# Finer first-tile stores for the pair-product kernel: a new split of the output into stores, their packing into the four `prod` slots, and the counts that tie VectorE, SP and ScalarE together

A Trainium2 kernel in raw Bass, reviewed for correctness before it was run.

## The reference

~~~python
import numpy as np
import jax
import jax.numpy as jnp
def _softmax(x, axis=-1):
    return jax.nn.softmax(x, axis=axis)
def _gelu(x):
    return jax.nn.gelu(x, approximate=True)
def _silu(x):
    return jax.nn.silu(x)
def _sigmoid(x):
    return jax.nn.sigmoid(x)
def _layernorm(x, axis=-1, eps=1e-05):
    m = jnp.mean(x, axis=axis, keepdims=True)
    v = jnp.var(x, axis=axis, keepdims=True)
    return (x - m) / jnp.sqrt(v + eps)
def _scatter_add(tgt, idx, src, axis=0):
    return tgt.at[idx].add(src)
def _segment_sum(src, seg, n):
    return jax.ops.segment_sum(src, seg, n)
kernel_name = 'mk_rec_standalone_d1_rec_r8_3e2244'
def setup_inputs(seed: int=0):
    np.random.seed(seed)
    _w = jnp.asarray
    def _rec_inputs():
        import jax
        import jax.numpy as jnp
        _rk = jax.random.key(seed)
        r_x = -0.000123307 + 1.00004 * jax.random.normal(jax.random.fold_in(_rk, 1), (512, 40, 128), jnp.float32)
        return r_x
    r_x = _rec_inputs()
    def _L0_rec_setup():
        import jax, jax.numpy as jnp
        import numpy as np
        NUM_FIELDS = 40
        EMB_DIM = 128
        BATCH = 256
        key = jax.random.key(seed)
        kx, kw = jax.random.split(key)
        x = jax.random.normal(kx, (BATCH, NUM_FIELDS, EMB_DIM), dtype=jnp.float32)
        W = jax.random.normal(kw, (EMB_DIM, EMB_DIM), dtype=jnp.float32) * np.float32(np.sqrt(1.0 / EMB_DIM))
        return {'x': x, 'W': W}
    _L0_rec_all = _L0_rec_setup()
    _L0_rec_in = {k: v for k, v in _L0_rec_all.items() if k in ('W',)}
    del _L0_rec_all
    return {'r_x': r_x, 'L0_rec_W': _L0_rec_in['W']}
def reference(r_x, L0_rec_W):
    import jax
    import jax.numpy as jnp
    def _L0_rec_ref(x, W):
        import jax, jax.numpy as jnp
        import numpy as np
        NUM_FIELDS = 40
        EMB_DIM = 128
        BATCH = 256
        vid = jnp.einsum('bfd,de->bfe', x, W)
        ii, jj = jnp.triu_indices(x.shape[1], k=1)
        return x[:, ii, :] * vid[:, jj, :]
    y = _L0_rec_ref(r_x, L0_rec_W)
    return y
_drawn_inputs = setup_inputs
def setup_inputs(seed=0):
    import zlib
    import numpy as np
    out = dict(_drawn_inputs(seed))
    spreads = {}
    factors = {}
    for name, (base, spread) in spreads.items():
        noise = np.random.default_rng([zlib.crc32(name.encode()), seed]).standard_normal(out[name].shape)
        drawn = base * np.exp(spread * noise) if base else spread * noise
        out[name] = jnp.asarray(drawn.astype(out[name].dtype))
    for name, factor in factors.items():
        out[name] = (out[name] * factor).astype(out[name].dtype)
    return out
~~~

## The kernel before

This version passed the check below.

~~~python
from contextlib import ExitStack
import concourse.bass as bass
from concourse import mybir
F32 = mybir.dt.float32
ALU = mybir.AluOpType
ACT = mybir.ActivationFunctionType
def pair_products_kernel(nc: bass.Bass, x: bass.AP, w: bass.AP, out: bass.AP):
    B, F, D = x.shape
    P = nc.NUM_PARTITIONS
    PAIRS = F * (F - 1) // 2
    TILES = B // P
    assert D == P and B % P == 0 and out.shape[1] == PAIRS
    GF = 512 // D
    GROUPS = F // GF
    GW = GF * D
    BUFS = 2
    assert F % GF == 0
    CP = F - 1
    CHUNKS = PAIRS // CP
    SLOTS = 4
    CW = CP * D
    assert PAIRS % CP == 0 and CHUNKS % SLOTS == 0
    PIECES = [(0, 0), (0, 1), (0, 3), (0, 6), (1, 0)]
    def cut_runs(step):
        runs, pair = [], 0
        for i in range(F - 1):
            j = i + 1
            while j < F:
                n = min(F - j, CP - pair % CP)
                if i == 0:
                    n = min(n, step - j % step)
                runs.append((pair // CP, pair % CP, i, j, n))
                pair += n
                j += n
        return runs
    x_tiles = x.rearrange("(t p) f d -> t p (f d)", p=P)
    out_tiles = out.rearrange("(t p) c d -> t p (c d)", p=P)
    with ExitStack() as ctx:
        def sb(name, shape):
            return ctx.enter_context(nc.sbuf_tensor(name, shape, F32))
        def psum(name, shape):
            return ctx.enter_context(nc.psum_tensor(name, shape, F32))
        def sem(name):
            return ctx.enter_context(nc.semaphore(name))
        xs = sb("xs", [P, 2 * F * D])
        vid = sb("vid", [P, 2 * F * D])
        prod = sb("prod", [P, SLOTS * CW])
        w_sb = sb("w_sb", [D, D])
        ident = sb("ident", [P, P])
        xT = sb("xT", [D, BUFS * GW])
        xT_ps = psum("xT_ps", [D, BUFS * GW])
        vid_ps = psum("vid_ps", [P, BUFS * GW])
        x_landed = {(half, k): sem(f"x_landed{half}_{k}") for half, k in PIECES}
        w_landed = sem("w_landed")
        ident_zeroed = sem("ident_zeroed")
        ident_ready = sem("ident_ready")
        transposed = sem("transposed")
        xT_ready = sem("xT_ready")
        projected = sem("projected")
        vid_ready = sem("vid_ready")
        chunk_ready = sem("chunk_ready")
        slot_stored = [sem(f"slot_stored{s}") for s in range(SLOTS)]
        block = ctx.enter_context(nc.Block())
        @block.gpsimd
        def _(pool):
            nc.gpsimd.memset(ident[:, :], 0.0).then_inc(ident_zeroed, 1)
            pool.wait_ge(ident_zeroed, 1)
            nc.gpsimd.affine_select(out=ident[:, :], in_=ident[:, :], compare_op=ALU.not_equal, fill=1.0,
                                    base=0, pattern=[[-1, P]], channel_multiplier=1).then_inc(ident_ready, 1)
        @block.tensor
        def _(pe):
            def transpose(g, g_half):
                buf = g_half % BUFS * GW
                for f in range(0, GW, D):
                    last = nc.tensor.transpose(xT_ps[:, buf + f:buf + f + D],
                                               xs[:, g_half * GW + f:g_half * GW + f + D], ident[:, :])
                last.then_inc(transposed, 1)
            def project(g, g_half):
                pe.wait_ge(xT_ready, g + 1)
                buf = g_half % BUFS * GW
                for f in range(0, GW, D):
                    last = nc.tensor.matmul(vid_ps[:, buf + f:buf + f + D], xT[:, buf + f:buf + f + D],
                                            w_sb[:, :], start=True, stop=True)
                last.then_inc(projected, 1)
            pe.wait_ge(ident_ready, 1)
            pe.wait_ge(w_landed, 16)
            with pe.Fori(0, TILES // 2) as u:
                for half in range(2):
                    g0 = (2 * u + half) * GROUPS
                    for k in range(GROUPS):
                        if (half, k) in x_landed:
                            pe.wait_ge(x_landed[half, k], 16 * (u + 1))
                        transpose(g0 + k, half * GROUPS + k)
                        if k > 0:
                            project(g0 + k - 1, half * GROUPS + k - 1)
                    project(g0 + GROUPS - 1, half * GROUPS + GROUPS - 1)
        @block.scalar
        def _(act):
            def load(t):
                for half, k in x_landed:
                    if half == t % 2:
                        end = min([c for h, c in x_landed if h == half and c > k] + [GROUPS])
                        act.dma_start(xs[:, (half * GROUPS + k) * GW:(half * GROUPS + end) * GW],
                                      x_tiles[t, :, k * GW:end * GW]).then_inc(x_landed[half, k], 16)
            def copy_xT(g):
                act.wait_ge(transposed, g + 1)
                buf = g % BUFS * GW
                nc.scalar.copy(xT[:, bass.ds(buf, GW)], xT_ps[:, bass.ds(buf, GW)]).then_inc(xT_ready, 1)
            def copy_vid(g):
                act.wait_ge(projected, g + 1)
                nc.scalar.copy(vid[:, bass.ds(g % (2 * GROUPS) * GW, GW)],
                               vid_ps[:, bass.ds(g % BUFS * GW, GW)]).then_inc(vid_ready, 1)
            load(0)
            load(1)
            for t in range(TILES):
                if t >= 2:
                    act.wait_ge(chunk_ready, (t - 1) * CHUNKS)
                    load(t)
                copy_xT(t * GROUPS)
                with act.Fori(t * GROUPS, (t + 1) * GROUPS - 1) as g:
                    copy_xT(g + 1)
                    copy_vid(g)
                copy_vid((t + 1) * GROUPS - 1)
        @block.vector
        def _(dve):
            def multiply_tile(t, runs):
                half = t % 2 * (F * D)
                for chunk, at, i, j, n in runs:
                    slot = chunk % SLOTS
                    used = t * (CHUNKS // SLOTS) + chunk // SLOTS
                    if at == 0 and not (isinstance(used, int) and used == 0):
                        dve.wait_ge(slot_stored[slot], 16 * used)
                    if i == 0:
                        dve.wait_ge(vid_ready, t * GROUPS + -(-(j + n) // GF))
                    lo = slot * CW + at * D
                    o = prod[:, lo:lo + n * D].rearrange("p (n d) -> p n d", d=D)
                    xi = xs[:, bass.ds(half + i * D, D)].unsqueeze(1).to_broadcast([P, n, D])
                    vj = vid[:, bass.ds(half + j * D, n * D)].rearrange("p (n d) -> p n d", d=D)
                    made = nc.vector.tensor_tensor(out=o, in0=xi, in1=vj, op=ALU.mult)
                    if at + n == CP:
                        made.then_inc(chunk_ready, 1)
            multiply_tile(0, cut_runs(2 * GF))
            with dve.Fori(1, TILES) as t:
                multiply_tile(t, cut_runs(F))
        @block.sync
        def _(sp):
            sp.dma_start(w_sb[:, :], w).then_inc(w_landed, 16)
            with sp.Fori(0, TILES) as t:
                for chunk in range(CHUNKS):
                    slot = chunk % SLOTS
                    sp.wait_ge(chunk_ready, t * CHUNKS + chunk + 1)
                    sp.dma_start(out_tiles[bass.ds(t, 1), :, chunk * CW:(chunk + 1) * CW],
                                 prod[:, slot * CW:(slot + 1) * CW]).then_inc(slot_stored[slot], 16)
            for stored in slot_stored:
                sp.wait_ge(stored, 16 * TILES * CHUNKS // SLOTS)
    return nc
def kernel(**inputs):
    import numpy as _np
    import concourse.bacc as _bacc
    from concourse import mybir as _mybir
    from concourse.bass_utils import run_bass_kernel_spmd as _run
    nc = _bacc.Bacc("TRN2", target_bir_lowering=False, num_devices=1)
    x = _np.ascontiguousarray(inputs["r_x"])
    w = _np.ascontiguousarray(inputs["L0_rec_W"])
    b, f, d = x.shape
    arrays = {"x_dram": x, "w_dram": w}
    args = [nc.dram_tensor(name, a.shape, _mybir.dt.from_np(a.dtype), kind="ExternalInput").ap()
            for name, a in arrays.items()]
    out = nc.dram_tensor("out_dram", (b, f * (f - 1) // 2, d), _mybir.dt.float32, kind="ExternalOutput").ap()
    pair_products_kernel(nc, *args, out)
    r = _run(nc, [arrays], core_ids=[0])
    return r.results[0]["out_dram"]
~~~

## The change

The kernel should begin storing products of the first batch tile before all of that tile's `vid` is ready. Tile 0 is therefore cut into pairs among the first 16 fields, then the rest of those rows, then the remaining rows in order. The small stores are packed several to a `prod` slot, each with its own DMA. Later tiles keep 20 equal stores of 39 pairs, continuing the slot rotation where tile 0 stopped.

~~~diff
--- before.py
+++ after.py
@@ -20,20 +20,44 @@
     SLOTS = 4
     CW = CP * D
     assert PAIRS % CP == 0 and CHUNKS % SLOTS == 0
     PIECES = [(0, 0), (0, 1), (0, 3), (0, 6), (1, 0)]
-    def cut_runs(step):
-        runs, pair = [], 0
-        for i in range(F - 1):
+    def first_pair(i, j):
+        return i * F - i * (i + 1) // 2 + j - i - 1
+    def rows_from(first_i):
+        stores, room = [], 0
+        for i in range(first_i, F - 1):
             j = i + 1
             while j < F:
-                n = min(F - j, CP - pair % CP)
-                if i == 0:
-                    n = min(n, step - j % step)
-                runs.append((pair // CP, pair % CP, i, j, n))
-                pair += n
+                if room == 0:
+                    stores.append([])
+                    room = CP
+                n = min(F - j, room)
+                stores[-1].append((i, j, n))
                 j += n
-        return runs
+                room -= n
+        return stores
+    NEAR = 4 * GF
+    first_stores = ([[(i, i + 1, NEAR - 1 - i)] for i in range(NEAR - 1)]
+                    + [[(i, NEAR, F - NEAR)] for i in range(NEAR - 1)]
+                    + rows_from(NEAR - 1))
+    later_stores = rows_from(0)
+    assert len(later_stores) == CHUNKS
+    first_places, stores_of_slot, fill, at = [], [0] * SLOTS, 0, 0
+    for store in first_stores:
+        n = sum(n for _, _, n in store)
+        if at + n > CP:
+            fill, at = fill + 1, 0
+        if at == 0:
+            stored_before = stores_of_slot[fill % SLOTS]
+        first_places.append((fill % SLOTS, at, stored_before))
+        stores_of_slot[fill % SLOTS] += 1
+        at += n
+    first_fills = fill + 1
+    def places(t):
+        for c in range(CHUNKS):
+            slot = (first_fills + c) % SLOTS
+            yield slot, 0, stores_of_slot[slot] + (t - 1) * (CHUNKS // SLOTS) + c // SLOTS
     x_tiles = x.rearrange("(t p) f d -> t p (f d)", p=P)
     out_tiles = out.rearrange("(t p) c d -> t p (c d)", p=P)
     with ExitStack() as ctx:
         def sb(name, shape):
@@ -57,9 +81,9 @@
         transposed = sem("transposed")
         xT_ready = sem("xT_ready")
         projected = sem("projected")
         vid_ready = sem("vid_ready")
-        chunk_ready = sem("chunk_ready")
+        store_ready = sem("store_ready")
         slot_stored = [sem(f"slot_stored{s}") for s in range(SLOTS)]
         block = ctx.enter_context(nc.Block())
         @block.gpsimd
         def _(pool):
@@ -113,47 +137,58 @@
             load(0)
             load(1)
             for t in range(TILES):
                 if t >= 2:
-                    act.wait_ge(chunk_ready, (t - 1) * CHUNKS)
+                    act.wait_ge(store_ready, len(first_stores) + (t - 2) * CHUNKS)
                     load(t)
                 copy_xT(t * GROUPS)
                 with act.Fori(t * GROUPS, (t + 1) * GROUPS - 1) as g:
                     copy_xT(g + 1)
                     copy_vid(g)
                 copy_vid((t + 1) * GROUPS - 1)
         @block.vector
         def _(dve):
-            def multiply_tile(t, runs):
+            def multiply(t, store, slot, at):
                 half = t % 2 * (F * D)
-                for chunk, at, i, j, n in runs:
-                    slot = chunk % SLOTS
-                    used = t * (CHUNKS // SLOTS) + chunk // SLOTS
-                    if at == 0 and not (isinstance(used, int) and used == 0):
-                        dve.wait_ge(slot_stored[slot], 16 * used)
-                    if i == 0:
-                        dve.wait_ge(vid_ready, t * GROUPS + -(-(j + n) // GF))
-                    lo = slot * CW + at * D
-                    o = prod[:, lo:lo + n * D].rearrange("p (n d) -> p n d", d=D)
+                lo = slot * CW + at * D
+                for i, j, n in store:
                     xi = xs[:, bass.ds(half + i * D, D)].unsqueeze(1).to_broadcast([P, n, D])
                     vj = vid[:, bass.ds(half + j * D, n * D)].rearrange("p (n d) -> p n d", d=D)
+                    o = prod[:, lo:lo + n * D].rearrange("p (n d) -> p n d", d=D)
                     made = nc.vector.tensor_tensor(out=o, in0=xi, in1=vj, op=ALU.mult)
-                    if at + n == CP:
-                        made.then_inc(chunk_ready, 1)
-            multiply_tile(0, cut_runs(2 * GF))
+                    lo += n * D
+                made.then_inc(store_ready, 1)
+            seen = 0
+            for store, (slot, at, stored_before) in zip(first_stores, first_places):
+                need = -(-max(j + n for _, j, n in store) // GF)
+                if need > seen:
+                    dve.wait_ge(vid_ready, need)
+                    seen = need
+                if at == 0 and stored_before > 0:
+                    dve.wait_ge(slot_stored[slot], 16 * stored_before)
+                multiply(0, store, slot, at)
             with dve.Fori(1, TILES) as t:
-                multiply_tile(t, cut_runs(F))
+                dve.wait_ge(vid_ready, (t + 1) * GROUPS)
+                for store, (slot, at, stored_before) in zip(later_stores, places(t)):
+                    dve.wait_ge(slot_stored[slot], 16 * stored_before)
+                    multiply(t, store, slot, at)
         @block.sync
         def _(sp):
+            def put(t, store, slot, at):
+                lo = first_pair(*store[0][:2])
+                n = sum(n for _, _, n in store)
+                sp.dma_start(out_tiles[bass.ds(t, 1), :, lo * D:(lo + n) * D],
+                             prod[:, slot * CW + at * D:slot * CW + (at + n) * D]).then_inc(slot_stored[slot], 16)
             sp.dma_start(w_sb[:, :], w).then_inc(w_landed, 16)
-            with sp.Fori(0, TILES) as t:
-                for chunk in range(CHUNKS):
-                    slot = chunk % SLOTS
-                    sp.wait_ge(chunk_ready, t * CHUNKS + chunk + 1)
-                    sp.dma_start(out_tiles[bass.ds(t, 1), :, chunk * CW:(chunk + 1) * CW],
-                                 prod[:, slot * CW:(slot + 1) * CW]).then_inc(slot_stored[slot], 16)
-            for stored in slot_stored:
-                sp.wait_ge(stored, 16 * TILES * CHUNKS // SLOTS)
+            for s, (store, (slot, at, _)) in enumerate(zip(first_stores, first_places)):
+                sp.wait_ge(store_ready, s + 1)
+                put(0, store, slot, at)
+            with sp.Fori(1, TILES) as t:
+                for c, (store, (slot, at, _)) in enumerate(zip(later_stores, places(t))):
+                    sp.wait_ge(store_ready, len(first_stores) + (t - 1) * CHUNKS + c + 1)
+                    put(t, store, slot, at)
+            for slot, _, stored in list(places(TILES))[:SLOTS]:
+                sp.wait_ge(slot_stored[slot], 16 * stored)
     return nc
 def kernel(**inputs):
     import numpy as _np
     import concourse.bacc as _bacc
~~~

## The check

The check is the build for the chip, then a run in the instruction-level simulator with its race detector on. The run must end, and the outputs must be finite and agree with the reference within bounds. The ways it can end:

A. it passes
B. a data race: two accesses to the same memory (SBUF, PSUM or DRAM) that nothing orders, a PSUM bank conflict among them
C. a semaphore race: a wait that different increments can meet, or an increment or clear that is not ordered with a wait and can change what the wait sees
D. deadlock or hang: instructions wait on each other for ever, whether the build finds the cycle, the simulator stops, or the run times out
E. NaN or inf turns up in an output or on the way
F. wrong values: finite, but they differ from the reference by more than the check allows
G. a read of memory that was never written or still holds another tile's data, or an access out of bounds
H. the build refuses the kernel: no space, an operand or instruction that the hardware rules do not allow, or a check of the builder such as low-precision accumulation
I. the chip stops the program with an error

## The review, before the run

The sizes are `F=40`, `D=128`, `TILES=4`, `GF=4`, `GROUPS=10`, `CP=39`, `CHUNKS=20`, `SLOTS=4` and `NEAR=16`.

**Coverage of the output.** The near stores hold 15+14+...+1 = 120 pairs. The 15 stores `(i, NEAR, F - NEAR)` hold 24 each, which is 360. `rows_from(15)` holds 300 as seven stores of 39 and one of 27. The sum is 780 in 38 stores.

`first_pair(0,1)=0`, `first_pair(0,16)=15`, `first_pair(1,2)=39` and `first_pair(2,4)=78`, so each store starts at the right column. Every store is contiguous in pair order, so one DMA per store is right. `rows_from(0)` gives exactly 20 stores.

**Packing into `prod`.** The fills are 15+14, then 13+12+11, then 10+9+8+7, then 6+5+4+3+2+1. Fifteen fills of 24 follow, then seven of 39 and one of 27. None exceeds 39, and `first_fills` is 27. The final `stores_of_slot` is 8, 9, 10, 11, which sums to 38. Regions within one fill are disjoint, so VectorE may write one part while a DMA reads another.

**Slot reuse (`slot_stored`).** This place deserves the least trust, because several DMAs on one semaphore can now be in flight. The Trainium skill's page on DMA warns that an intermediate count does not say which transfer landed.

Every wait here asks for the full total. `stored_before` is taken only at `at == 0`, and it counts every earlier store of that slot. The next increment of that semaphore comes from a store that follows this fill's own `store_ready`. Fill 4, for example, waits for 32 after exactly two stores from slot 0. A later store cannot fill in the count.

Tile 1 begins at fill 27, slot `(27+0)%4 = 3`, and waits for 16·11. At `c=4` it waits for 16·12. Each later tile adds five stores per slot, matching `(t - 1) * (CHUNKS // SLOTS)`. The final waits use `places(4)`: 8+15, 9+15, 10+15 and 11+15 stores, which are the exact totals.

**`store_ready`.** VectorE increments it once per store, on the last multiply: 38 in tile 0, then 20 per tile. SP waits `s + 1`, then `len(first_stores) + (t - 1) * CHUNKS + c + 1`, in the same order as VectorE. Raising it on the last multiply of an in-order engine is the pattern of the earlier version.

**Reuse of `xs` and `vid`.** ScalarE waits `len(first_stores) + (t - 2) * CHUNKS`, which is 38 at t=2 and 58 at t=3. That is the end of tile t-2 on VectorE, the last reader of that half. Both `load(t)` and the later `copy_vid` follow this wait.

**Reads of `vid` and `xs`.** Near stores need ceil(16/4)=4 groups and the others need 10. The `seen` guard drops only repeated waits. Fields i ≤ 14 of `xs` lie in groups 0 to 3, whose landing is implied by `vid_ready >= 4` through the PE and ScalarE chain. Later tiles wait `(t + 1) * GROUPS`.

**Deadlock.** ScalarE first waits on `store_ready` at t=2, when all of tiles 0 and 1 has been projected and copied. VectorE then needs only SP's stores, and SP needs only earlier VectorE work. No cycle exists.

**PE and PSUM.** That pipeline is untouched: transposes and projections still alternate over two banks per buffer, with the same waits.

**Build.** SBUF use is about 163 KiB per partition, as before. Operands with n=1 already occurred in the old last row. `bass.ds(0, 1)` on `out_tiles` keeps the shape that the dynamic slice had. An integer plus a loop expression is new, but a product in that order and a subtraction were already used. The smallest store moves 512 B per partition.

**Numerics.** The same fp32 products are formed from the same operands. No byte of `prod` is stored before it is written, because SP waits for each store's `store_ready` and store widths equal the summed run widths.

Chances: A 0.89, B 0.02, C 0.03, D 0.01, E 0.005, F 0.015, G 0.005, H 0.02, I 0.005.

Forecast: A

## The result

The version passed the check.

## Why

The run with the race detector passed. No variant with a part left out is shown, so the reasons below come from counting the printed lines. The slips described are not run.

**Several stores on one slot semaphore.** Slot 0 first holds a fill of 15 + 14 pairs, sent as two DMAs that may both be in flight on `slot_stored[0]`. Fill 4 reuses the slot. Its wait comes from `stored_before = stores_of_slot[fill % SLOTS]`, which counts stores rather than fills and is 2 there. `dve.wait_ge(slot_stored[slot], 16 * stored_before)` therefore asks for 32, all that the two DMAs can give. No third DMA can help reach it, because SP issues the next store of slot 0 only after VectorE has written fill 4.

A count of one per fill would ask for 16. Increments from either DMA could meet that while the second still reads pairs 15 to 28 of the slot. Fill 4 writes pairs 0 to 23, so pairs 15 to 23 would collide.

**The hand-over to later tiles.** Tile 0 leaves totals of 8, 9, 10 and 11. Each later tile puts exactly five stores in every slot, so `stores_of_slot[slot] + (t - 1) * (CHUNKS // SLOTS) + c // SLOTS` is the number already issued on that slot. The last waits ask for 23, 24, 25 and 26 stores. These sum to 98, which is 38 + 3 × 20. The offset `first_fills + c` only continues the rotation. Starting again at slot 0 would keep the counts right, since each slot still gets five stores per tile.

**Packing inside a slot.** VectorE may write one part of a fill while SP reads another part. They are disjoint: `at += n` starts each store of a fill behind the one before, `if at + n > CP:` opens a new fill before 39 pairs are exceeded, and both engines take `slot` and `at` from the same `first_places`.

**Reuse of `xs` and `vid`.** ScalarE waits for `len(first_stores) + (t - 2) * CHUNKS`, which is 38 at t=2 and 58 at t=3. Those are the last stores of tiles 0 and 1. The old formula would have given 20 at t=2, after the 15 near stores and five of the 24-pair stores. The load could then overwrite field rows that VectorE still has to read.

**Inputs ready.** Near stores end below field 16 and wait for four groups of `vid`. The stores after them need ten. Rows of `xs` are covered through the same chain, because PE waits for the load before it transposes. Later tiles wait for `(t + 1) * GROUPS`.

**Output places.** Every store is one contiguous range of pairs that starts at `first_pair(*store[0][:2])`, and the widths of tile 0 sum to 780. An order of pairs that broke contiguity inside one store would be misplaced by `put`, which sends one contiguous range per store.

**Progress.** ScalarE's first wait on `store_ready` comes after all copies of tiles 0 and 1. VectorE can therefore finish tile 0 without that wait.

**Not settled.** The pass shows no timing, so whether tile 0's output starts leaving earlier is open. It also does not show how close any wait came to being decisive.

## On a chip

The simulator pass does not show how two stores on one `slot_stored` semaphore interleave on a chip. There the Trainium skill's DMA page says an intermediate count identifies no transfer; the code waits only for full totals, so the argument should carry over, but no chip run is shown. The time gained or lost by 38 stores in tile 0 in place of 20 is also open, and nothing shown measures it.

## The review in hindsight

The forecast was right. The deciding step was to treat `slot_stored` as a count of stores and not of fills, and to check that "A later store cannot fill in the count." With the totals 8, 9, 10 and 11 carried into `places(t)` and on to the final waits, the largest risk of the change was closed by numbers.

The second good step was to recompute ScalarE's wait as 38 and 58. That line sits in an engine whose code hardly changed, yet it depends on how many stores tile 0 now has.

One remark can be added to a step that was right. The review listed the slot at which tile 1 begins as part of the check, but did not say that the starting slot has no bearing on correctness. Any start gives each slot five stores per tile. This does not affect the conclusion.

## What to carry to other kernels

When one transfer per buffer becomes several on the same semaphore, check that each reuse waits for the sum of all increments issued so far, and that no later transfer can add to that sum before the wait is met. The Trainium skill's DMA page says why a smaller count does not tell which transfer has landed. When the number of increments per trip becomes uneven, recompute every wait on that semaphore, those in otherwise unchanged engines and the final drain included.
